# A change to a kernel

A Trainium2 kernel in Tile for eight cores. Each change is traced through the code before it is run; then its result is given, and at the end why.

## The inputs

From the reference program:

~~~python
kernel_name = 'mk_adj_preln_d1_adj_r2_415518'
_drawn_inputs = setup_float32
def setup_float32(seed: int=0):
    np.random.seed(seed)
    _w = jnp.asarray
    def _rec_inputs():
        import jax
        import jax.numpy as jnp
        _gk = jax.random.key(0)
        x = -0.0005207 + 1.001 * jax.random.normal(jax.random.fold_in(_gk, 1), (8192, 256), jnp.float32)
        _a = jax.random.bernoulli(jax.random.fold_in(_gk, 2), 0.000976562, (8192, 8192))
        _a = jnp.logical_or(_a, jnp.eye(8192, dtype=bool))
        _af = _a.astype(jnp.float32)
        _af = _af * jax.random.uniform(jax.random.fold_in(_gk, 3), (8192, 8192), jnp.float32, 0.05, 1)
        adj = _af
        return (x, adj)
    x, adj = _rec_inputs()
    def _L0_gnn_setup():
        import jax, jax.numpy as jnp
        import numpy as np
        N = 2048
        IN_F = 256
        OUT_F = 256
        key = jax.random.key(0)
        k1, k2, k3, k4 = jax.random.split(key, 4)
        x = jax.random.normal(k1, (N, IN_F), dtype=jnp.float32)
        adj = jax.random.uniform(k2, (N, N), dtype=jnp.float32)
        bound = 1.0 / np.sqrt(IN_F)
        W = jax.random.uniform(k3, (OUT_F, IN_F), minval=-bound, maxval=bound, dtype=jnp.float32)
        b = jax.random.uniform(k4, (OUT_F,), minval=-bound, maxval=bound, dtype=jnp.float32)
        return {'x': x, 'adj': adj, 'W': W, 'b': b}
    _L0_gnn_all = _L0_gnn_setup()
    _L0_gnn_in = {k: v for k, v in _L0_gnn_all.items() if k in ('W', 'b')}
    del _L0_gnn_all
    return {'x': x, 'adj': adj, 'L0_gnn_W': _L0_gnn_in['W'], 'L0_gnn_b': _L0_gnn_in['b']}
def setup_float32(seed=0):
    import zlib
    import numpy as np
    out = dict(_drawn_inputs(seed))
    spreads = {}
    factors = {}
    for name, (base, spread) in spreads.items():
        noise = np.random.default_rng([zlib.crc32(name.encode()), seed]).standard_normal(out[name].shape)
        drawn = base * np.exp(spread * noise) if base else spread * noise
        out[name] = jnp.asarray(drawn.astype(out[name].dtype))
    for name, factor in factors.items():
        out[name] = (out[name] * factor).astype(out[name].dtype)
    return out
def setup_inputs():
    return {k: jnp.asarray(v).astype(jnp.bfloat16) for k, v in setup_float32(0).items()}
~~~

## The kernel

This version passes the check below.

~~~python
import concourse.tile as tile
from concourse import mybir
from concourse.libnrt import (
    CoreAddress,
    get_dma_mask_from_physical,
    logical_to_physical_core_id,
)
from concourse.masks import make_identity
BF = mybir.dt.bfloat16
F32 = mybir.dt.float32
U32 = mybir.dt.uint32
ACT = mybir.ActivationFunctionType
ALU = mybir.AluOpType
ENG = mybir.EngineType
GROUP = [list(range(8))]
EPS = 1e-5
STEPS = 8
PERIOD = 7.8
def pe_plan():
    loaded = [10.5, 17.0] + [17.0 + PERIOD * n for n in range(1, STEPS - 1)]
    summed = [t + 2.0 for t in loaded]
    flipped = [t + 4.0 for t in loaded]
    arrived = [t + 4.8 for t in summed]
    when = {(i, s): max(flipped[i], arrived[s]) for i in range(STEPS) for s in range(STEPS)}
    clock, plan = 0.0, []
    for end in summed + [arrived[-1]]:
        plan.append([])
        while clock < end and when:
            ready = [p for p, t in when.items() if t <= clock]
            if not ready:
                clock = min(when.values())
                continue
            pair = min(ready)
            if clock + 1.05 > end + 0.5:
                break
            plan[-1].append(pair)
            del when[pair]
            clock += 1.05
        clock = max(clock, end) + 0.5
    plan.append(sorted(when))
    return plan
AHEAD = [[1, 2, 3], [4, 5], [6, 7], [], [], [], [], []]
LAST = [0, 2, 4, 1, 6, 3, 5, 7]
def input_shard_spec():
    eight = ("core_a", "core_b", "hbm")
    return {"x": (eight, None), "adj": (eight, None)}
def route_to_rank0(arm):
    logical = arm.logical - arm.logical % 8
    phys = logical_to_physical_core_id(logical, arm.node_id_4)
    to = CoreAddress.from_physical(phys)
    return to.pnc, to.rid, get_dma_mask_from_physical(arm.pa.phys, phys)
def kernel(tc, ins, outs):
    nc = tc.nc
    x, adj, W, b = ins["x"], ins["adj"], ins["L0_gnn_W"], ins["L0_gnn_b"]
    out = outs[0]
    adj_v = adj.rearrange("(m bb x e) (c a w) -> bb e a x m c w", m=4, bb=4, x=32, e=2, c=8, a=4)
    x_v = x.rearrange("(m bb x e) f -> m x bb (e f)", m=4, bb=4, x=32, e=2)
    out_v = out.rearrange("(c m bb x e) f -> bb e m x c f", c=8, m=4, bb=4, x=32, e=2)
    with (
        tc.sbuf_pool(name="const", bufs=1) as cp,
        tc.sbuf_pool(name="work", bufs=2) as wp,
        tc.sbuf_pool(name="stage", bufs=5) as sp,
        tc.sbuf_pool(name="tpool", bufs=20) as tp,
        tc.psum_pool(name="acc", bufs=1) as pacc,
        tc.psum_pool(name="pmisc", bufs=1) as pm,
    ):
        ident = cp.tile([128, 128], BF, name="ident")
        ind = cp.tile([128, 32], F32, name="ind")
        ones = cp.tile([1, 128], F32, name="ones")
        wsb = cp.tile([128, 2, 256], BF, name="wsb")
        wT = cp.tile([128, 2, 256], BF, name="wT")
        bsb = cp.tile([128, 256], BF, name="bsb")
        xt = cp.tile([128, STEPS, 256], BF, name="xt")
        xb = cp.tile([128, STEPS, 256], F32, name="xb")
        dcol = cp.tile([128, STEPS], F32, name="dcol")
        st = cp.tile([128, STEPS, 6], F32, name="st")
        mv = cp.tile([128, STEPS, 2], F32, name="mv")
        rstd = cp.tile([128, STEPS], F32, name="rstd")
        nmr = cp.tile([128, STEPS], F32, name="nmr")
        mhalf = cp.tile([128, STEPS], F32, name="mhalf")
        hT = cp.tile([128, STEPS, 2, 128], BF, name="hT")
        G = [cp.tile([128, 8, 256], BF, name=f"G{k}") for k in range(STEPS)]
        R = [cp.tile([128, 8, 256], BF, name=f"R{k}") for k in range(STEPS)]
        po = [pacc.tile([128, 2, 256], F32, name=f"po{i}") for i in range(4)]
        junk = R[STEPS - 1][:].rearrange("p r f -> p (r f)")
        stage, T, started, plan = {}, {}, set(), pe_plan()
        left = {i: 64 for i in range(STEPS)}
        h, hw, rs, g = {}, {}, {}, {}
        def load(k, halves=(0, 1)):
            src = adj_v[k // 2, k % 2]
            for mh in halves:
                stage[k, mh] = sp.tile([128, 2, 8, 256], BF, name="A")
                for m in range(2):
                    for a in range(4):
                        nc.sync.dma_start(
                            out=stage[k, mh][32 * a : 32 * a + 32, m], in_=src[a][:, 2 * mh + m]
                        )
        def stats(k):
            nc.vector.bn_stats(st[:, k, :], xt[:, k, :])
            nc.vector.bn_aggr(mv[:, k, :], st[:, k, :])
        def inv_std(lo, hi):
            s = slice(lo, hi)
            nc.vector.tensor_scalar(rstd[:, s], mv[:, s, 1], EPS, None, op0=ALU.add)
            nc.gpsimd.tensor_tensor(out=rstd[:, s], in0=rstd[:, s], in1=mhalf[:, s], op=ALU.pow)
            nc.vector.scalar_tensor_tensor(
                out=nmr[:, s], in0=mv[:, s, 0], scalar=-1.0, in1=rstd[:, s],
                op0=ALU.mult, op1=ALU.mult,
            )
        def norm_h(k):
            h[k] = wp.tile([128, 256], BF, name="h")
            nc.scalar.activation(
                h[k][:], xt[:, k, :], ACT.Relu, bias=nmr[:, k : k + 1], scale=rstd[:, k : k + 1]
            )
        def norm_t(k):
            ph = pm.tile([128, 2, 128], BF, name="pt")
            for fh in range(2):
                nc.tensor.transpose(ph[:, fh, :], h[k][:, 128 * fh : 128 * fh + 128], ident[:])
            nc.vector.tensor_copy(hT[:, k], ph[:])
        def norm_w(k):
            hw[k] = pm.tile([128, 256], F32, name="pw", bufs=2)
            for fh in range(2):
                nc.tensor.matmul(
                    hw[k][:], lhsT=hT[:, k, fh, :], rhs=wT[:, fh, :], start=(fh == 0), stop=(fh == 1)
                )
        def pe_block(i, s, c):
            bb, e = s // 2, s % 2
            bank, half = i // 2, i % 2
            left[i] -= 1
            lhsT = T[i, bb][:].bitcast(BF).rearrange("p c m (x e) -> p c e (m x)", e=2)
            nc.tensor.matmul(
                po[bank][:, half, :],
                lhsT=lhsT[:, c, e, :],
                rhs=G[s][:, c, :],
                start=bank not in started,
                stop=left[i] == 0,
                skip_group_check=True,
            )
            started.add(bank)
        def run(pairs):
            for i, s in pairs:
                for c in range(8):
                    pe_block(i, s, c)
        def act_sum(k, m):
            src = stage[k, m // 2][:, m % 2].rearrange("p c w -> p (c w)")
            nc.scalar.activation(junk, src, ACT.Copy, accum_out=rs[k][:, m : m + 1])
        def dve_sum(k, m):
            src = stage[k, m // 2][:, m % 2].rearrange("p c w -> p (c w)")
            nc.vector.tensor_scalar(
                src, src, 1.0, 0.0, op0=ALU.mult, op1=ALU.add, accum_out=rs[k][:, m : m + 1]
            )
        def flip(k, mh, bb):
            if mh == 0:
                T[k, bb] = tp.tile([128, 8, 4, 32], U32, name="T")
            src = stage[k, mh][:].rearrange("p m c w -> p (m c w)").bitcast(U32).rearrange(
                "p (m c bb x) -> p m c bb x", m=2, c=8, bb=4
            )
            nc.vector.transpose(
                out=T[k, bb][:].rearrange("p c m x -> p m c x")[:, 2 * mh : 2 * mh + 2],
                in_=src[:, :, :, bb, :],
            )
        order = tc.manual_schedule(
            engines={ENG.PE, ENG.SP, ENG.DVE, ENG.Activation, ENG.Pool}
        )
        with (
            tc.collective(
                replica_groups=GROUP, shared_outs=[t[:] for t in G + R], sems=2 * STEPS
            ) as cc,
            order,
        ):
            for m in range(4):
                nc.sync.dma_start(
                    out=xt[32 * m : 32 * m + 32].rearrange("p (bb e) f -> p bb (e f)", e=2), in_=x_v[m]
                )
            nc.sync.dma_start(out=wsb[:], in_=W.rearrange("(h p) f -> p h f", p=128))
            load(0)
            nc.sync.dma_start(out=bsb[:], in_=b[:].partition_broadcast(128))
            nc.gpsimd.memset(mhalf[:], -0.5)
            nc.gpsimd.memset(ones[:], 1.0)
            warm = wp.tile([128, 1], F32, name="warm", bufs=1)
            nc.scalar.activation(warm[:], mhalf[:, 0:1], ACT.Relu)
            make_identity(nc, ident[:])
            nc.vector.reduce_sum(
                ind[:], ident[:].rearrange("p (a y) -> p y a", a=4), axis=mybir.AxisListType.X
            )
            stats(0)
            inv_std(0, 1)
            for k in range(1, STEPS):
                stats(k)
            inv_std(1, STEPS)
            norm_h(0)
            for fh in range(2):
                pw = pm.tile([128, 2, 128], BF, name="pt")
                for oh in range(2):
                    nc.tensor.transpose(pw[:, oh, :], wsb[:, oh, 128 * fh : 128 * fh + 128], ident[:])
                nc.scalar.copy(wT[:, fh, :], pw[:].rearrange("p a c -> p (a c)"))
            norm_t(0)
            norm_w(0)
            for k in range(STEPS):
                if k + 1 < STEPS:
                    load(k + 1)
                rs[k] = wp.tile([128, 4], F32, name="rs")
                on_act = 2 if k == 0 else 3
                for m in range(on_act):
                    act_sum(k, m)
                for bb in range(4):
                    flip(k, 0, bb)
                if k > 0:
                    nc.vector.scalar_tensor_tensor(
                        out=xb[:, k - 1, :], in0=g[k - 1][:], scalar=dcol[:, k - 1 : k],
                        in1=xb[:, k - 1, :], op0=ALU.mult, op1=ALU.add,
                    )
                for m in range(on_act, 4):
                    dve_sum(k, m)
                run(plan[k])
                pd = pm.tile([128, 1], F32, name="pd")
                nc.tensor.matmul(
                    pd[:], lhsT=ones[:], rhs=ones[:, 0:1], start=True, stop=False, skip_group_check=True
                )
                for m in range(4):
                    nc.tensor.matmul(
                        pd[32 * m : 32 * m + 32], lhsT=ind[:], rhs=rs[k][:, m : m + 1],
                        start=False, stop=True, skip_group_check=True, tile_position=(0, 32 * m),
                    )
                for bb in range(4):
                    flip(k, 1, bb)
                d = dcol[:, k : k + 1]
                deg = wp.tile([128, 1], F32, name="deg")
                nc.scalar.copy(deg[:], pd[:])
                nc.gpsimd.tensor_tensor(out=d, in0=deg[:], in1=mhalf[:, 0:1], op=ALU.pow)
                g[k] = wp.tile([128, 256], BF, name="g", bufs=3)
                nc.scalar.activation(g[k][:], hw[k][:], ACT.Copy, scale=d)
                cc.remote_dma_broadcast_einops(
                    G[k][:], g[k][:], remote_sem=cc.sems[k], repeat="R p f -> S p R f"
                )
                cc.wait_inc(cc.sems[k], 16, acquire=[G[k][:]])
                nc.gpsimd.tensor_tensor(out=xb[:, k, :], in0=xt[:, k, :], in1=bsb[:], op=ALU.add)
                for n in AHEAD[k]:
                    norm_h(n)
                    norm_t(n)
                if k + 1 < STEPS:
                    norm_w(k + 1)
            nc.vector.scalar_tensor_tensor(
                out=xb[:, STEPS - 1, :], in0=g[STEPS - 1][:], scalar=dcol[:, STEPS - 1 : STEPS],
                in1=xb[:, STEPS - 1, :], op0=ALU.mult, op1=ALU.add,
            )
            run(plan[STEPS])
            for i in LAST:
                run([p for p in plan[-1] if p[0] == i])
                nc.vector.scalar_tensor_tensor(
                    out=R[i][:, 0, :], in0=po[i // 2][:, i % 2, :], scalar=dcol[:, i : i + 1],
                    in1=xb[:, i, :], op0=ALU.mult, op1=ALU.add,
                )
            for arm in tc.SwitchCoreId([ENG.Pool, ENG.SP]):
                rank = arm.logical % 8
                pid, rid, mask = route_to_rank0(arm)
                for i in LAST:
                    sem = cc.sems[STEPS + i]
                    if rank:
                        cc.remote_dma(
                            R[i][:, rank, :], R[i][:, 0, :], remote_sem=sem,
                            pid=pid, routing_id=rid, dma_engine_mask=mask,
                        )
                        continue
                    cc.wait_inc(sem, 3 * 16 + 4 * 8, acquire=[R[i][:, 1:, :]])
                    for m in range(4):
                        nc.sync.dma_start(
                            out=out_v[i // 2, i % 2, m], in_=R[i][32 * m : 32 * m + 32]
                        )
~~~

## The check

Each version is built for the chip and then run in the instruction-level simulator with its race detector on. The run must end, and the outputs must be finite and agree with the reference within bounds. A version can fail by a data race, a semaphore race, a deadlock, NaN or inf, wrong values, a read of memory that it has not written, or a refusal by the build. The simulator fills memory that was never written with NaN and refuses most reads of bytes that still belong to an earlier tile. Tile gives a tile its slot at its first write; tiles of one tag take their slots in the order in which the code first writes them, while other ready work may be reordered; a deadlock over slots is found when the kernel is built.

## Change 1, to the kernel above

~~~diff
--- before.py
+++ after.py
@@ -17,10 +17,10 @@
 STEPS = 8
 PERIOD = 7.8
 def pe_plan():
-    loaded = [10.5, 17.0] + [17.0 + PERIOD * n for n in range(1, STEPS - 1)]
-    summed = [t + 2.0 for t in loaded]
+    loaded = [9.8, 16.1] + [16.1 + PERIOD * n for n in range(1, STEPS - 1)]
+    summed = [t + 2.2 for t in loaded]
     flipped = [t + 4.0 for t in loaded]
-    arrived = [t + 4.8 for t in summed]
+    arrived = [t + 4.6 for t in summed]
     when = {(i, s): max(flipped[i], arrived[s]) for i in range(STEPS) for s in range(STEPS)}
     clock, plan = 0.0, []
     for end in summed + [arrived[-1]]:
@@ -186,7 +186,6 @@
             inv_std(0, 1)
             for k in range(1, STEPS):
                 stats(k)
-            inv_std(1, STEPS)
             norm_h(0)
             for fh in range(2):
                 pw = pm.tile([128, 2, 128], BF, name="pt")
@@ -204,11 +203,8 @@
                     act_sum(k, m)
                 for bb in range(4):
                     flip(k, 0, bb)
-                if k > 0:
-                    nc.vector.scalar_tensor_tensor(
-                        out=xb[:, k - 1, :], in0=g[k - 1][:], scalar=dcol[:, k - 1 : k],
-                        in1=xb[:, k - 1, :], op0=ALU.mult, op1=ALU.add,
-                    )
+                if k == 0:
+                    inv_std(1, STEPS)
                 for m in range(on_act, 4):
                     dve_sum(k, m)
                 run(plan[k])
@@ -221,28 +217,30 @@
                         pd[32 * m : 32 * m + 32], lhsT=ind[:], rhs=rs[k][:, m : m + 1],
                         start=False, stop=True, skip_group_check=True, tile_position=(0, 32 * m),
                     )
-                for bb in range(4):
-                    flip(k, 1, bb)
                 d = dcol[:, k : k + 1]
                 deg = wp.tile([128, 1], F32, name="deg")
-                nc.scalar.copy(deg[:], pd[:])
+                g[k] = wp.tile([128, 256], BF, name="g", bufs=3)
+                flip(k, 1, 0)
+                nc.vector.tensor_copy(deg[:], pd[:])
+                flip(k, 1, 1)
                 nc.gpsimd.tensor_tensor(out=d, in0=deg[:], in1=mhalf[:, 0:1], op=ALU.pow)
-                g[k] = wp.tile([128, 256], BF, name="g", bufs=3)
-                nc.scalar.activation(g[k][:], hw[k][:], ACT.Copy, scale=d)
+                nc.vector.tensor_scalar(g[k][:], hw[k][:], d, None, op0=ALU.mult)
+                flip(k, 1, 2)
+                flip(k, 1, 3)
                 cc.remote_dma_broadcast_einops(
                     G[k][:], g[k][:], remote_sem=cc.sems[k], repeat="R p f -> S p R f"
                 )
                 cc.wait_inc(cc.sems[k], 16, acquire=[G[k][:]])
                 nc.gpsimd.tensor_tensor(out=xb[:, k, :], in0=xt[:, k, :], in1=bsb[:], op=ALU.add)
+                nc.gpsimd.scalar_tensor_tensor(
+                    out=xb[:, k, :], in0=g[k][:], scalar=d, in1=xb[:, k, :],
+                    op0=ALU.mult, op1=ALU.add,
+                )
                 for n in AHEAD[k]:
                     norm_h(n)
                     norm_t(n)
                 if k + 1 < STEPS:
                     norm_w(k + 1)
-            nc.vector.scalar_tensor_tensor(
-                out=xb[:, STEPS - 1, :], in0=g[STEPS - 1][:], scalar=dcol[:, STEPS - 1 : STEPS],
-                in1=xb[:, STEPS - 1, :], op0=ALU.mult, op1=ALU.add,
-            )
             run(plan[STEPS])
             for i in LAST:
                 run([p for p in plan[-1] if p[0] == i])
~~~

### Trace

1. The diff, hunk by hunk.
 - `pe_plan`: `loaded`, `summed` and `arrived` change. This alters which (i, s) pairs run in which step, and so the reads of `T` and `G` and the release of tag "T".
 - `inv_std(1, STEPS)` leaves the preamble. It touches `rstd`, `nmr` and `mv`, columns 1..7.
 - The DVE update of `xb[:, k-1]` goes, and `inv_std(1, STEPS)` stands there at k == 0.
 - The `flip(k, 1, bb)` calls are interleaved with a DVE copy of `pd` and a DVE scaling of `hw[k]`. Both were on ScalarE. This touches tags "pd", "pw", "deg" and "g".
 - `xb[:, k]` is finished by a new `nc.gpsimd.scalar_tensor_tensor`.
 - The final DVE update of `xb[:, 7]` goes.

2. Can `plan[k]` hold a pair whose operands are traced later? `run(plan[k])` is traced before `flip(k, 1, ...)` and before the broadcast of `g[k]`.
 A pair is taken only if its time is at most `clock`, under `while clock < end`, with end = summed[k] = loaded[k] + 2.2. But flipped[k] = loaded[k] + 4.0 and arrived[k] = summed[k] + 4.6, both later than end. So i < k and s < k in every `plan[k]`.
 For `plan[8]`, end is arrived[7], so s is at most 6, and all flips are already traced. The list has ten entries, and `plan[-1]` is the remainder. Operand availability holds whatever the pair cost 1.05 and the gap 0.5 are.

3. Does the new plan still release enough "T" slots out of 20? Times are summed 12.0, 18.3, 26.1, 33.9, 41.7, 49.5, 57.3, 65.1; flipped 13.8, 20.1, 27.9, 35.7, 43.5, 51.3, 59.1, 66.9; arrived 16.6, 22.9, 30.7, 38.5, 46.3, 54.1, 61.9, 69.7.
 - plan[0] is empty and the clock becomes 17.1. plan[1] = (0,0), then the clock is 20.6.
 - plan[2] = (1,0), (0,1), (1,1): T[0,0] and T[1,0] are done. The clock is 28.4.
 - plan[3] = (2,0), (2,1), (0,2), (1,2), (2,2): T[2,0] is done. The clock is 36.2.
 - plan[4] = (3,0), (3,1), (3,2), (0,3), (1,3): T[3,0], T[0,1], T[1,1] are done, six in all. The clock is 42.2.
 - plan[5] = (2,3), (3,3), (4,0), (4,1), (0,4), (1,4), (2,4): three more, nine in all. The clock is 50.05.
 - plan[6] = (3,4), (4,2), (4,3), (4,4), (0,5), (1,5), (2,5): T[4,1], T[0,2], T[1,2], T[2,2], thirteen in all.
 Step k has first-written 4(k+1) tiles, so k = 5, 6, 7 need 4, 8 and 12 releases. Before their flips 6, 9 and 13 are available. The margin at k = 7 is one tile, and it suffices.

4. Accumulation under the new order: bank 0 opens with (0,0), bank 1 with (2,0), bank 2 with (4,0). The other half's first matmul finds cleared bits, because `start=bank not in started` fires once per bank. The Trainium skill's PSUM page describes exactly this: one `first_mm` clears the whole bank, and later groups on disjoint columns overwrite. Each i still counts 64 blocks.

5. Who writes `rstd` and `nmr` before each read? `norm_h(0)` reads column 0, written by `inv_std(0, 1)`. The readers of columns 1..3 are in `AHEAD[0]`, at the end of step 0, after `if k == 0: inv_std(1, STEPS)`. `mv` columns 1..7 are written in the preamble. The Pool `pow` inside stands ahead of the `dcol` `pow` of step 0 and depends on the DVE add and on Pool's earlier memset of `mhalf`, so DVE's wait for it is met.

6. Is there a cycle in the new DVE order: `flip(k,1,0)`, copy of `pd`, `flip(k,1,1)`, scaling with `d`, the rest? The copy waits for PE's `pd` matmuls, which follow `run(plan[k])`. By step 2 those need flips of i < k, already ahead on DVE, and `G[s]` with s < k.
 Step 0: PE has no blocks; `pd` needs `rs[0]` from two `act_sum` and two `dve_sum`, all earlier. Step 4: PE needs T[0..3] and G[0..3]. Step 7: T up to 5 and G up to 6.
 The scaling waits for Pool's `pow`. Ahead of that on Pool are at most the broadcast, wait and `xb` work of step k-1. That wait needs every core's broadcast k-1, and no such broadcast needs anything of step k. No cycle appears, across cores either.

7. PSUM: 4 `po` banks, one "pt", two "pw", one "pd" make eight, unchanged. DVE may read PSUM; the copy and the scaling each have one PSUM tensor input, and `d` is a [128,1] SBUF scalar. Outputs are in SBUF. Does the next `pd` write collide with the copy? Tile orders the tag's reuse after `nc.vector.tensor_copy(deg[:], pd[:])`; likewise the "pw" slot.

8. `junk` is `R[7]`, and remote cores later write rank 0's `R[7]`. Formerly `g[7]` came from ScalarE, after its own `act_sum` in queue order; that order is gone. Can a peer now write while rank 0 still writes junk? A peer sends R[7] only after using G[7], which contains rank 0's `g[7]`. That needs `d`, hence `pd`, hence `rhs=rs[k][:, m : m + 1]` for m = 0..2, the `accum_out` of the same three ScalarE instructions. Their completion waits replace the lost order.

9. `g`, three buffers: `g[3]`'s first write needs `g[0]` released by its broadcast and by Pool's reader, both of step 0. The tile() call moved, but the first-write order did not. `flip(k, 1, *)` still follows `dve_sum`, and "A" slots are reused from step k-1's flips, so SP's loads meet no new wait.

10. The new Pool instruction: `out=xb[:, k, :]`, `in0=g[k][:]` bf16, `scalar=d`, `in1=xb[:, k, :]`. All are in SBUF, so the ban on GpSimd touching PSUM is kept. All start at partition 0. It reads `xb[:, k]` from the preceding Pool add and `d` from Pool `pow`, on the same partitions. Output and input overlap exactly, element for element.
 The value is (x + b) + g·d, as before, and the final DVE read comes after it by tracked dependence. For k = 7 the removed tail update is covered by the same line. Whether this opcode is accepted on GpSimd the Trainium skill does not say; it shows tensor_tensor there and no rule against this form.

11. Weighing: data, slots and queue order all close. The riskiest new access is Pool's `scalar_tensor_tensor` on `xb[:, k, :]`; its data are closed by the `tensor_tensor` directly before it and the DVE write of `g[k]`. A refusal of that opcode remains the main residual risk, followed by the one-tile margin of "T" at k = 7. The forecast is that the version passes.

Verdict before the run: it passes the check (chance of passing: 77 in 100).

### Result

The version was refused by the build.

~~~text
ValueError: I-273: Engine Pool is invalid for TensorScalarPtr instruction. Must be DVE. A scalar_tensor_tensor runs only on the Vector engine (DVE), and the compiler refuses the program. Use nc.vector.scalar_tensor_tensor
~~~

## Trying a fix

Steps 10 and 11 left open whether Pool accepts this opcode. The message settles it: Pool is invalid for TensorScalarPtr, here the added `nc.gpsimd.scalar_tensor_tensor`, the kernel's only such call. In this fused form the update needs DVE; at the same place it still follows Pool's `xb` add and writes of `g[k]` and `d`.

~~~diff
--- before.py
+++ after.py
@@ -233,5 +233,5 @@
                 cc.wait_inc(cc.sems[k], 16, acquire=[G[k][:]])
                 nc.gpsimd.tensor_tensor(out=xb[:, k, :], in0=xt[:, k, :], in1=bsb[:], op=ALU.add)
-                nc.gpsimd.scalar_tensor_tensor(
+                nc.vector.scalar_tensor_tensor(
                     out=xb[:, k, :], in0=g[k][:], scalar=d, in1=xb[:, k, :],
                     op0=ALU.mult, op1=ALU.add,
~~~

The operand form already passed on DVE in the original kernel. DVE now waits for Pool's `xb` add of step k; Pool's earlier work needs only `deg` and `g[k]`, both earlier on DVE, and `cc.wait_inc` holds no engine, so no cycle forms. Tag "g" keeps its release order, and the recounted plan gives 6, 9 and 13 "T" releases against 4, 8 and 12. A second fault hidden by the refusal is the remaining risk. Chance of passing: 88 in 100.

The patched version passed the check.

The run confirms that the refusal was the engine's and that the DVE order builds and ends; it was not a chip run. The patch cures the fault for the check. It gives up Pool's share of the update and puts DVE's later work behind Pool's add. The old places, after the next step's first flips and at the tail for k = 7, stood in the passing kernel but were not run with this change. The forecast's "needs only `deg` and `g[k]`" is too narrow: that add also reads the loaded `xt` and `bsb`.

## Why change 1 failed

The rule comes from the build's message: an opcode must be one that its engine accepts, whatever memory its operands lie in, and `scalar_tensor_tensor` belongs to the Vector engine alone. Before the change both `xb` updates, in the loop and at the tail, were issued through `nc.vector`, which kept them within it. The refusal needs no particular trip, value or order of events.

On a chip. The build refuses this version, so no program exists and nothing reaches a chip.

The trace in hindsight. Step 10 is where the forecast failed. It checked memory, partitions, overlap and dependence, then left the opcode open and closed on finding "no rule against this form". Step 11 ranked the opcode as the main residual risk, yet still forecast a pass.

Evidence against it was printed. Every `scalar_tensor_tensor` in the passing kernel is on `nc.vector`, while the compute it issues directly through `nc.gpsimd` is only `memset` and `tensor_tensor`. The Trainium skill's VectorE page names `scalar_tensor_tensor` among that engine's instructions. That was a warning; the flat rule comes only from the message.

Step 6 also erred in treating `cc.wait_inc` as work ahead on Pool. By default it executes nothing and holds no engine; later accesses to the acquired `G[k]` wait. Its finding of no cycle does not suffer. Step 9's account of tag "A" is wrong in part: with five slots, `load(k + 1)` reuses those of `stage[k - 2, 1]` and `stage[k - 1, 0]`, and the last two flips that read the first of these now stand behind DVE's scaling by `d` of step k-2. So SP's loads do meet a new indirect wait, but that `d` needs none of these later loads, and no cycle follows.

Step 3's counts hold, with one tile to spare at k = 6 (9 released, 8 needed) and at k = 7. The patched version keeps that plan and passed with it.

To carry over. When a change moves an instruction to another engine, check that the engine accepts that opcode as well as its operands. A fused `scalar_tensor_tensor` moved from `nc.vector` to `nc.gpsimd` is refused even with every operand in SBUF, where plain `tensor_tensor` calls were accepted.
